# A change to a kernel

A Trainium2 kernel in raw Bass. Each change is traced through the code before it is run; then its result is given, and at the end why.

## The inputs

The reference program's inputs, by name, type and shape:

~~~text
x: float32 [2, 512, 256]
ctx_1024: float32 [2, 1024, 256]
mask_BxS2_if0: int32 [2, 1024]
g_xattn: float32 [4]
g_ffn: float32 [4]
L0_xattn_Wk: float32 [256, 256]
L0_xattn_bk: float32 [256]
L0_xattn_Wv: float32 [256, 256]
L0_xattn_bv: float32 [256]
L0_xattn_Wq: float32 [256, 256]
L0_xattn_bq: float32 [256]
L0_xattn_Woff: float32 [80, 256]
L0_xattn_boff: float32 [80]
L0_xattn_Wo: float32 [256, 256]
L0_xattn_bo: float32 [256]
L0_ffn_rhs: float32 [256, 256]
L1_xattn_Wq: float32 [16, 256, 8]
L1_xattn_Wk: float32 [16, 256, 8]
L1_xattn_Wv: float32 [16, 256, 8]
L1_xattn_Wo: float32 [128, 256]
L1_ffn_Wg: float32 [256, 8]
L1_ffn_bg: float32 [8]
L1_ffn_W1: float32 [8, 256, 1024]
L1_ffn_W2: float32 [8, 1024, 256]
L2_xattn_Wq: float32 [256, 256]
L2_xattn_bq: float32 [256]
L2_xattn_Wk: float32 [256, 256]
L2_xattn_bk: float32 [256]
L2_xattn_Wv: float32 [256, 256]
L2_xattn_bv: float32 [256]
L2_xattn_Wo: float32 [256, 256]
L2_xattn_bo: float32 [256]
L2_ffn_w1_w: float32 [1024, 256]
L2_ffn_w1_s: float32 [1024]
L2_ffn_w2_w: float32 [1024, 256]
L2_ffn_w2_s: float32 [1024]
L2_ffn_h1_w: float32 [1024, 1024]
L2_ffn_h1_s: float32 [1024]
L2_ffn_h2_w: float32 [1024, 1024]
L2_ffn_h2_s: float32 [1024]
L2_ffn_w3_w: float32 [256, 1024]
L2_ffn_w3_s: float32 [256]
L3_xattn_Wq: float32 [256, 32]
L3_xattn_bq: float32 [32]
L3_xattn_Wk: float32 [256, 32]
L3_xattn_bk: float32 [32]
L3_xattn_Wv: float32 [256, 32]
L3_xattn_bv: float32 [32]
L3_xattn_Wo: float32 [32, 256]
L3_xattn_bo: float32 [256]
L3_ffn_W_r: float32 [256, 256]
L3_ffn_W_k: float32 [256, 256]
L3_ffn_W_v: float32 [256, 256]
L3_ffn_mu_r: float32 [256]
L3_ffn_mu_k: float32 [256]
~~~

## The kernel

This version passes the check below. Parts that the changes do not touch are left out, as marked.

~~~python
from contextlib import ExitStack
import concourse.bass as bass
from concourse import mybir
F32 = mybir.dt.float32
BF16 = mybir.dt.bfloat16
F32R = mybir.dt.float32r
I32 = mybir.dt.int32
ALU = mybir.AluOpType
ACT = mybir.ActivationFunctionType
AX = mybir.AxisListType
P = 128
D = 256
DC = D // P
B = 2
S = 512
M = 1024
T = B * S
NT = T // P
QT = S // P
CT = B * M
NCT = CT // P
CH = 512
EPS_LN = 1e-5
MAGIC = 1.5 * 2.0**23
H0, HD0, NK = 16, 16, 5
HK = H0 * NK
LEFT = (-NK) // 2
WIN = 8
NWIN = 3
BACK = 5
ROWS = M + S + 8
ATT = {1: (16, 8, 256 ** -0.5), 2: (16, 16, 0.25), 3: (8, 4, 1.0 / float(32.0 ** 0.5))}
HG = 2
KT = M // P
PARTS = 2
PROD = 3
HALF_P = P // HG
SHIFT_ROWS = 2
SQ = 32
KQ_BUFS = 4
PROBS = 6
NGROUPS = {l: B * ATT[l][0] // HG for l in ATT}
GROUP0 = {l: sum(NGROUPS[i] for i in range(1, l)) for l in range(1, 5)}
EW = {l: ATT[l][0] * ATT[l][1] for l in ATT}
EC = {l: max(1, EW[l] // P) for l in ATT}
PREP0 = {l: sum(EC[i] * CT // CH for i in range(1, l)) for l in range(1, 5)}
QCH0 = {l: sum(EC[i] * T // CH for i in range(1, l)) for l in range(1, 5)}
GEN_STEPS = M // WIN - 1
GEN_LINKS = 10
def keys_and_queries(gi):
    return 16 * 2 * HG * (gi // KQ_BUFS + 1)
def cleared(l, g):
    return GROUP0[l] + l + g + 1
def contexts_read(l, g):
    return (GROUP0[l] + g) // 2 + 1 - (l - 1)
def chunk_rows(k):
    return chunk_of(k)[1]
def chunk_of(k):
    l = next(l for l in ATT if k < PREP0[l + 1])
    j = k - PREP0[l]
    return l, min(P, EW[l]), j // (CT // CH), j % (CT // CH)
LN_AT = {0: 0, 2: 1, 3: 2, 4: 3, 5: 4, 6: 5, 7: 6}
OUT_AT = {0: 0, 1: 1, 2: 2, 4: 3, 5: 4, 6: 5}
CTX_BANKS0 = {0: 0, 1: 2 * DC, 2: 2 * DC + 2 * EC[1], 3: 2 * DC + 2 * EC[1] + 2 * EC[2]}
HALVES = HG * QT * 2
# ... lines 66 to 72 stand in the diff
WEIGHT_SLOTS = (2, 6)
LN_HOLDS = {3: 8, 4: 60, 5: 22, 6: 12, 7: 16}
QUERY_HOLDS = {1: 16, 2: 20, 3: 22}
CTX_HOLD, UNIT_HOLD, MIX_HOLD = 14, 44, 22
COPY_SLOT = 1
CLEAR_SLOT = 1
CTX_SLOT = 4
XN0 = {s: s * NT for s in range(8)}
LATE_LOADS = 2 + 3 * 2 + 2 * 3
STORE_LAG = 3
PBUFS = 4
KCHUNKS = PREP0[4]
PREP_BANKS = (2, 3, 4, 5)
VW = sum(EW.values())
V0 = {l: sum(EW[i] for i in range(1, l)) for l in ATT}
RESTS = [0] * 6 + [1] * 3 + [2] * 6 + [1]
assert sum(RESTS) == KCHUNKS
KV_EARLY = (0, 1, 2, KT - 1)
LN0_BANKS = ((0, 1), (6, 7))
QT0_BANKS = ((6, 7), (0, 1))
FLAG_AT = QT
OUT0_BANKS = (6, 4)
TOKENS_AT_MAX, QUERY_AT_MAX, SPLIT_AT_MAX = 3, 7, 10
QT_BANKS = (0, 1, 6, 7)
KV_FIRST = QT + 2
KV_SEQ = [b * KT + i for b in range(B) for i in (0, KT - 1, *range(1, QT + 1))] + [b * KT + i for b in range(B) for i in range(QT + 1, KT - 1)]
assert KCHUNKS == 2 * NT == NCT
def schedule(l):
    steps, turns, u, total = [], 0, 0, NGROUPS[l] * HALVES
    batch = NGROUPS[l] // B
    finish = {}
    for b in range(B - 1):
        first = NGROUPS[l] * KT - LEAD // HG + 1
        assert first > (b + 1) * batch * KT + CTX_SLOT
        for i, step in enumerate([("heads", (b, c)) for c in range(EC[l])] + [("out", (b, i)) for i in range(2)]):
            finish[first + i] = step
        last = first + EC[l] + 2
        finish[last] = ("variance", b)
        finish[last + NORMAL_LAG] = ("normalise", b)
    def turn(kind, *what):
        nonlocal turns
        steps.append((kind, *what, turns))
        turns += 1
    def maxima(upto):
        nonlocal u
        while u < min(upto, total):
            turn("max", u)
            u += 1
            if l == 1 and u in (TOKENS_AT_MAX, QUERY_AT_MAX, SPLIT_AT_MAX):
                steps.append((("late tokens", "late query", "late split")[(TOKENS_AT_MAX, QUERY_AT_MAX, SPLIT_AT_MAX).index(u)],))
            if u % HALVES == 0:
                steps.append(("shift", u // HALVES - 1))
            if u <= LEAD and u % HG == 0:
                steps.append(("warm",))
    def context(g):
        turn("context", g)
        steps.append(("normal", *steps[-1][1:]))
    for g in range(NGROUPS[l]):
        for kt in range(KT):
            sl = g * KT + kt
            maxima(LEAD + HG * sl - sl % 2)
            if u == total and LEAD + HG * (sl - 1) >= total and sl not in finish:
                for _ in range(TAIL_HOLDS):
                    turn("hold")
            steps.append(("score", g, kt))
            maxima(LEAD + HG * sl)
            if sl % 2 and sl >= VALUES_LAG:
                steps.append(("values", (sl - VALUES_LAG) // KT, (sl - VALUES_LAG) % KT // 2))
            if kt == COPY_SLOT and g:
                steps.append(("copy", g - 1))
            if kt == CTX_SLOT and g and g % 2 == 0:
                context(g - 1)
            if sl in finish and finish[sl][0] in ("heads", "out"):
                turn(*finish[sl])
            elif sl in finish:
                steps.append(finish[sl])
    steps += [("values", NGROUPS[l] - 1, m) for m in range((KT - VALUES_LAG + 1) // 2, KT // 2)] + [("copy", NGROUPS[l] - 1)]
    context(NGROUPS[l] - 1)
    steps.append(("tokens", 0))
    for c in range(EC[l]):
        turn("heads", (B - 1, c))
    for i in range(2):
        turn("out", (B - 1, i))
    return steps
E_MOE, F_MOE = 8, 1024
FM = F_MOE // P
CAP = 176
SUB = CAP // 2
OVER = (T - 1) // CAP
SLOT_ROWS = -(-(E_MOE + OVER) * CAP // P) * P
UP_PER_BANK = CH // CAP
MOE_BUFS = 3
F_GLU = 1024
NF = F_GLU // P
GC = F_GLU
UP_FS = GC // (2 * DC * P)
UP_CHUNKS = NF // UP_FS
W3_CHUNKS = NF * D // GC
GLU_HALF = list(range(UP_CHUNKS + 2 * NF))
W3_FIRST = len(GLU_HALF)
GLU_ORDER = GLU_HALF[:-NF] + [W3_FIRST + i for i in range(W3_CHUNKS)] + GLU_HALF[-NF:] + GLU_HALF
GLU_RAW = 3
TOKENS_AT = NF // 2
GLU_CHUNKS = W3_FIRST + W3_CHUNKS
SCAN_EACH = -(-GLU_CHUNKS // E_MOE)
BF16_REST = 0xFFFF
BLOCKS = 3 * NF
def raw_loads(n):
    return len(range(n % GLU_RAW, GLU_CHUNKS, GLU_RAW)) + n // GLU_RAW + 1
def glu_half(n):
    return int(n >= len(GLU_HALF) + W3_CHUNKS)
def glu_blocks(n):
    c = GLU_ORDER[n]
    return glu_half(n) * BLOCKS + ((c + 1) * UP_FS if c < UP_CHUNKS else NF + c + 1 - UP_CHUNKS)
def glu_buffer(n):
    return sum(c < W3_FIRST for c in GLU_ORDER[:n]) % 2
def build(nc, io):
    with ExitStack() as ctx:
        def sb(name, shape, dt=F32):
            return ctx.enter_context(nc.sbuf_tensor(name, shape, dt))
        def sem(name):
            return ctx.enter_context(nc.semaphore(name))
        st_bank = [ctx.enter_context(nc.psum_tensor(f"st_bank{i}", [P, 2, CH], F32)) for i in range(2)]
        bank = [st_bank[i // 2][:, i % 2, :] for i in range(4)]
        bank += [ctx.enter_context(nc.psum_tensor(f"bank{i}", [P, CH], F32))[:, :] for i in range(4, 8)]
        kv_table = nc.dram_tensor("kv_table", [B, ROWS, 2 * D], F32).ap()
        kparts = {l: nc.dram_tensor(f"kparts{l}", [ATT[l][0] * ATT[l][1], PROD, CT], F32).ap() for l in ATT}
        qparts = {l: nc.dram_tensor(f"qparts{l}", [ATT[l][0] * ATT[l][1], PROD, T], F32).ap() for l in ATT}
        slot_in = nc.dram_tensor("slot_in", [SLOT_ROWS, D], F32).ap()
        slot_out = nc.dram_tensor("slot_out", [SLOT_ROWS, D], F32).ap()
        x = sb("x", [P, NT, D])
        xn = sb("xn", [P, NT, D])
        xnT = sb("xnT", [P, DC, T])
        with nc.sbuf_tensor("ctxT", [P, DC, CT], F32) as ctxT:
            pass
        g_x = [sb(f"g_x{i}", [P, DC, T], F32R) for i in range(2)]
# ... lines 209 to 211 left out
        identb = sb("identb", [P, P], BF16)
# ... lines 213 to 215 left out
        before = sb("before", [P, P], BF16)
# ... lines 217 to 232 left out
        class Region:
            def __init__(self, at=0):
                self.at = at
            def take(self, shape, dt=F32):
# ... lines 237 to 240 left out
                ap = arena[:, self.at:self.at + words]
                self.at += words
                assert self.at <= ARENA, self.at
# ... lines 244 to 284 left out
        qp_mm, qp_hi, qp_lo = sem("qp_mm"), sem("qp_hi"), sem("qp_lo")
# ... lines 286 to 290 left out
        st_mm, exp_ready, pv_mm, pv_done = sem("st_mm"), sem("exp_ready"), sem("pv_mm"), sem("pv_done")
# ... lines 292 to 321 left out
        w0kv_at = r.at
        a_w0kv = r.take([DC, 2 * D])
        a_bkv = r.take([2 * D])
        w0q_at = r.at
# ... lines 326 to 330 left out
        kv0_at = r.at
# ... lines 332 to 343 left out
        end_l0 = r.at
# ... lines 345 to 352 left out
        assert r3.at <= w0q_at
# ... lines 354 to 374 left out
        after_att = r.at
# ... lines 376 to 389 left out
        sums = [r.take([2 * E_MOE]) for _ in range(4)]
# ... lines 391 to 398 left out
        assert r.at <= after_att
        r = Region(GLU_WORDS)
        assert r.at >= after_att
# ... lines 402 to 417 left out
        assert r.at <= kv0_at + 4 * 2 * D
        i8xq, i8xT = r.take([NT, D], BF16), r.take([DC, T], BF16)
        i8xr, i8xsc, i8sc_bc = r.take([NT]), r.take([NT]), r.take([D])
        assert r.at <= kv0_at + 4 * 2 * D + NT * D
# ... lines 422 to 436 left out
        def bc(ap, shape):
            return ap.to_broadcast(shape)
# ... lines 439 to 460 left out
        def _(sp):
# ... lines 462 to 544 left out
            def load_rows(l, g, dst, src, cols):
                H, dh, _ = ATT[l]
                gi, h0 = GROUP0[l] + g, (g % (H // HG)) * HG
                for i in range(HG):
                    head = src[(h0 + i) * dh:(h0 + i + 1) * dh, :, cols].rearrange("d c t -> (d c) t")
                    at = i * HALF_P + SHIFT_ROWS
                    sp.dma_start(dst[at:at + PROD * dh].bitcast(F32), head).then_inc(kq_ld[gi % KQ_BUFS], 16)
# ... lines 552 to 558 left out
            def queries_load(l, g):
# ... lines 560 to 564 left out
                k = QCH0[l] + g % (ATT[l][0] // HG) * HG * ATT[l][1] // P * 2 + b
                sp.wait_ge(qp_st[k % 2], 16 * PARTS * (k // 2 + 1))
                load_rows(l, g, Qc[gi % KQ_BUFS], qparts[l], slice(b * S, (b + 1) * S))
            def shift_load(l, g):
                gi = GROUP0[l] + g
                sp.wait_ge(max_lo, gi + 1)
                for i in range(SHIFT_ROWS):
                    sp.dma_start(Qc[gi % KQ_BUFS][i:i + HALF_P + 1:HALF_P].bitcast(F32).rearrange("h (q n) -> h q n", q=QT),
# ... lines 573 to 637 left out
            for slots in (slot_in, slot_out):
                sp.dma_start(slots.rearrange("(p a) d -> p (a d)", p=P).rearrange("p (k d) -> p k d", d=D // 2),
                             bc(zero_row[:].unsqueeze(1), [P, SLOT_ROWS // P * 2, D // 2])).then_inc(slots_zeroed, 16)
# ... lines 641 to 651 left out
        def _(pool):
# ... lines 653 to 656 left out
            pool.tensor_copy(identb[:], ident[:]).then_inc(consts_ready, 1)
# ... lines 658 to 677 left out
            for n in range(2 * NT):
# ... lines 679 to 682 left out
                if n < NT:
                    pool.wait_ge(q0_ready, t // 2 + 1)
                    pool.tensor_tensor(a_prod[n % 2], a_win[n % NWIN], bc(a_q0[:, t, :].unsqueeze(1), [P, WIN, D]), ALU.mult).then_inc(prod_ready, 1)
                else:
                    pool.wait_ge(attw_ready, t + 1)
                    pool.tensor_tensor(by_row(a_prod[n % 2]).rearrange("p (h d) j -> p j h d", h=H0), a_win[n % NWIN].rearrange("p j (h d) -> p j h d", h=H0),
                                       bc(a_A[t % 3].rearrange("p h j -> p j h").unsqueeze(3), [P, WIN, H0, HD0]), ALU.mult).then_inc(prod_ready, 1)
            def shift_rows(l, g, shifts, contexts):
# ... lines 691 to 695 left out
                for h in range(HG):
                    ins = pool.memset(Qc[gi % KQ_BUFS][h * HALF_P:h * HALF_P + SHIFT_ROWS].bitcast(F32), 0.0)
# ... lines 698 to 701 left out
            def attention(l):
# ... lines 703 to 709 left out
                for step in schedule(l):
# ... lines 711 to 722 left out
                    elif step[0] == "normal" and step[1] < NGROUPS[l] - 1:
# ... lines 724 to 730 left out
                        ch.link(pool.tensor_tensor(rsum_p, sums[:, :, :, dh], bc(minus_one[:, 0:1].unsqueeze(2), [P, QT, 2 * HG]), ALU.pow))
                        pool.tensor_tensor(dst, sums[:, :, :, 0:dh], bc(rsum_p.unsqueeze(3), [P, QT, 2 * HG, dh]), ALU.mult).then_inc(norm_ready, 1)
# ... lines 733 to 762 left out
        def _(act):
# ... lines 764 to 874 left out
            for g in range(KQ_BUFS):
                if g:
                    act.activation(Kc[g], bc(onesf[:, 0:1], [P, M]), ACT.Copy, scale=-1.0)
                act.activation(Qc[g], bc(zero_row[:, 0:1], [P, CH]), ACT.Copy).then_inc(kq_clear, 1)
# ... lines 879 to 890 left out
            def q_store(l, k, i):
                n, j = min(P, EW[l]), k - QCH0[l]
                c, q = j // 2, j % 2
                act.wait_ge(qp_lo if i else qp_hi, k + 1)
                rows, copies = qparts[l][c * P:c * P + n, :, q * CH:(q + 1) * CH], 1 if i else PARTS
                act.dma_start(rows[:, PARTS:] if i else rows[:, 0:PARTS],
                              bc(qph[k % 2][i][0:n].bitcast(F32).unsqueeze(1), [n, copies, CH])).then_inc(qp_st[k % 2], 16)
            def query_part(l, j):
                n, k = min(P, EW[l]), QCH0[l] + j
# ... lines 900 to 908 left out
            def attention(l):
                H, dh, scale = ATT[l]
                n = min(P, EW[l])
                if l > 1:
                    for j in range(QCH0[l + 1] - QCH0[l]):
                        query_part(l, j)
                        if j >= 1:
                            q_store(l, QCH0[l] + j - 1, 1)
                    q_store(l, QCH0[l + 1] - 1, 1)
# ... lines 918 to 1016 left out
        def _(pe):
            def hold_clock(n, b):
                for _ in range(n):
                    pe.matmul(bank[b], identb[:], bc(identb[:].unsqueeze(1), [P, CH // P, P]), start=True, stop=True)
# ... lines 1021 to 1123 left out
            def out0_bias(b):
                for i in range(QT // 2):
                    pe.matmul(bank[OUT0_BANKS[b] + i], onesf[0:1, :], bc(bo0[:].unsqueeze(1), [1, 2, D]), start=True, stop=False)
# ... lines 1127 to 1133 left out
            for c in range(DC):
                for i in range(DC):
                    ins = pe.transpose(bank[c][:, 0:D // 2].bitcast(BF16)[:, i * P:(i + 1) * P], i8wq[:, i, c * P:(c + 1) * P], identb[:])
# ... lines 1137 to 1139 left out
            for i in range(DC):
                ins = pe.matmul(bank[OUT0_BANKS[0]][:, i * P:(i + 1) * P], bc(i8wsc[:, i:i + 1], [P, P]), ident[:], start=True, stop=True)
            ins.then_inc(i8_bc, 1)
            def i8_transposes(b):
                pe.wait_ge(i8_qT, DC)
                for t in range(b * QT, (b + 1) * QT):
                    pe.wait_ge(i8_xq, t + 1)
                    for c in range(DC):
                        ins = pe.transpose(bank[b * DC + c][:, 0:CH // 2].bitcast(BF16)[:, (t % QT) * P:(t % QT + 1) * P], i8xq[:, t, c * P:(c + 1) * P], identb[:])
# ... lines 1149 to 1157 left out
                        ins.then_inc(out_mm, 2)
            i8_transposes(0)
            i8_products(0)
            def ln_transposes(stage, batches=range(B)):
                transposes(xn, xnT_mm, 0, D, xn_ready, XN0[stage], batches)
            def query_product(l, j):
                n, k = min(P, EW[l]), QCH0[l] + j
                c, q = j // 2, j % 2
                pe.wait_ge(xnT_ready, LN_AT[2 * l] * 4 + (2 if j == 0 else 4))
                for i in range(DC):
                    ins = pe.matmul(bank[j][0:n, :], w[l]["q"][:, i, c * P:c * P + n], xnT[:, i, q * CH:(q + 1) * CH], start=(i == 0), stop=(i == DC - 1))
                ins.then_inc(qp_mm, 1)
            def attention(l):
                H, dh, _ = ATT[l]
                n = min(P, EW[l])
                stage = 2 * l
                if l > 1:
                    for j in range(QCH0[l + 1] - QCH0[l]):
                        query_product(l, j)
                    hold_clock(QUERY_HOLDS[l], 4)
                else:
                    hold_clock(QUERY_HOLDS[l], 1)
                    pe.wait_ge(x_ready, stage * NT)
                order = schedule(l)
                rotation = [step for step in order if step[0] in ("max", "context", "heads", "out", "hold")]
                def bank_read(place):
                    step = rotation[place - len(TURN_BANKS)]
                    kind, what = step[0], step[1]
                    if kind == "hold":
                        return max_fin, GROUP0[l] + 1
                    if kind == "max":
                        return max_red, GROUP0[l] * HALVES + what + 1
                    if kind == "heads":
                        return ctxT_ready, CTX_BANKS0[l] + what[0] * EC[l] + what[1] + 1
                    if kind == "out":
                        return x_ready, stage * NT + what[0] * QT + what[1] * 2 + 2
                    if what < NGROUPS[l] - 1:
                        return ctx_read, contexts_read(l, what)
                    return norm_ready, (GROUP0[l] + what) // 2 + 1
                def row_max(u, place):
                    g, hh, qt, half = u // HALVES, u % HG, u // (2 * HG) % QT, u // HG % 2
                    gi, rows = GROUP0[l] + g, slice(hh * HALF_P, (hh + 1) * HALF_P)
                    if u % HALVES == 0:
                        pe.wait_ge(kq_clear, cleared(l, g))
                        pe.wait_ge(kq_ld[gi % KQ_BUFS], keys_and_queries(gi))
                    if place >= len(TURN_BANKS):
                        pe.wait_ge(*bank_read(place))
                    pe.matmul(bank[TURN_BANKS[place % 3]], Qc[gi % KQ_BUFS][rows, qt * P:(qt + 1) * P], Kc[gi % KQ_BUFS][rows, half * CH:(half + 1) * CH],
                              start=True, stop=True).then_inc(max_mm, 1)
                def hold_bank(place):
                    pe.wait_ge(*bank_read(place))
                    rows = slice(place % 3 % HG * HALF_P, (place % 3 % HG + 1) * HALF_P)
                    pe.matmul(bank[TURN_BANKS[place % 3]], identb[rows], bc(identb[rows].unsqueeze(1), [HALF_P, CH // P, P]), start=True, stop=True)
                def score(g, kt):
                    gi = GROUP0[l] + g
                    sl = gi * KT + kt
                    if sl == GROUP0[l] * KT:
                        pe.wait_ge(qp_lo, QCH0[l + 1])
                    if kt == 0:
                        pe.wait_ge(shift_ld[gi % KQ_BUFS], 16 * SHIFT_ROWS * (gi // KQ_BUFS + 1))
                    if sl >= 2:
                        pe.wait_ge(exp_ready, sl - 1)
                    for hh in range(HG):
                        rows = slice(hh * HALF_P, (hh + 1) * HALF_P)
                        ins = pe.matmul(st_bank[sl % 2][:, hh, :], Kc[gi % KQ_BUFS][rows, kt * P:(kt + 1) * P], Qc[gi % KQ_BUFS][rows, :], start=True, stop=True)
                    ins.then_inc(st_mm, 1)
                def values(g, m):
                    gi = GROUP0[l] + g
                    b, h0 = g // (H // HG), (g % (H // HG)) * HG
                    sl = gi * KT + 2 * m
                    pe.wait_ge(exp_ready, sl + 2)
                    if m == 0:
                        pe.wait_ge(pv_evac, gi) if g else pe.wait_ge(pv_done, l)
                    for i in range(2):
                        for hh in range(HG):
                            tiles = prob[(sl + i) % PROBS][:, hh, :].rearrange("p (j a q) -> p a j q", a=2, q=P)
                            for a in range(2):
                                at = (a * HG + hh) * 32
                                ins = pe.matmul(bank[7][at:at + dh + 1, 0:D], vaug[l][:, b * KT + 2 * m + i, h0 + hh, :], tiles[:, a],
                                                start=(m == 0 and i == 0), stop=(m == KT // 2 - 1 and i == 1))
                    ins.then_inc(pv_mm, 1)
# ... lines 1239 to 1245 stand in the diff
                    pe.wait_ge(*bank_read(place))
                    turned = bank[TURN_BANKS[place % 3]].rearrange("p (t r e) -> p t r e", t=QT, r=2)
                    for i in range(2):
                        for j in range(QT // 2):
                            ins = pe.transpose(turned[:, 2 * j:2 * j + 2, i, :], pvs[i][:, j * P:(j + 1) * P], ident[:])
                    ins.then_inc(pv_tr, 1)
                def turn_heads(which, place):
                    b, c = which
                    pe.wait_ge(norm_ready, (GROUP0[l] + (b + 1) * NGROUPS[l] // B) // 2)
                    pe.wait_ge(*bank_read(place))
                    for q in range(QT):
                        ins = pe.transpose(bank[TURN_BANKS[place % 3]][0:n, q * P:(q + 1) * P], xn[:, b * QT + q, c * P:c * P + n], ident[:])
                    ins.then_inc(ctxT_mm, 1)
                def output(which, place):
                    b, i = which
                    pe.wait_ge(ctxT_ready, CTX_BANKS0[l] + (b + 1) * EC[l])
                    pe.wait_ge(*bank_read(place))
                    for j in range(2):
                        t = b * QT + 2 * i + j
                        o = bank[TURN_BANKS[place % 3]][:, j * D:(j + 1) * D]
                        for c in range(EC[l]):
                            ins = pe.matmul(o, xnT[0:n, c, t * P:(t + 1) * P], w[l]["o"][:, c, :], start=(c == 0), stop=(c == EC[l] - 1 and l == 1))
                        if l > 1:
                            ins = pe.matmul(o, onesf[0:1, :], w[l]["bo"][:], start=False, stop=True)
                        ins.then_inc(out_mm, 1)
                if l == 1:
                    pe.wait_ge(prepv_evac, NCT)
                for step in order:
                    if step[0] == "max":
                        row_max(*step[1:])
                    elif step[0] == "hold":
                        hold_bank(*step[1:])
                    elif step[0] == "warm":
                        warm()
                    elif step[0] == "score":
                        score(*step[1:])
                    elif step[0] == "values":
                        values(*step[1:])
                    elif step[0] == "context":
                        turn_context(*step[1:])
                    elif step[0] == "tokens":
                        ln_transposes(2 * l + 1, [step[1]])
                    elif step[0] == "late tokens":
                        ln_transposes(2, [1])
                    elif step[0] == "late query":
                        query_product(1, 1)
                    elif step[0] == "heads":
                        turn_heads(*step[1:])
                    elif step[0] == "out":
                        output(*step[1:])
            ln_transposes(2, [0])
            query_product(1, 0)
            i8_transposes(1)
            i8_products(1)
            attention(1)
            hold_clock(LN_HOLDS[3], 2)
            ln_transposes(3, [1])
            pe.wait_ge(xnT_ready, (LN_AT[3] + 1) * 4)
            pe.wait_ge(moe_small, 32)
            for t in range(NT):
                o = bank[6][:, t * E_MOE:(t + 1) * E_MOE]
                for i in range(DC):
                    ins = pe.matmul(o, xnT[:, i, t * P:(t + 1) * P], wg[:, i, :], start=(i == 0), stop=(i == DC - 1))
            ins.then_inc(lg_mm, 1)
            for l in (2, 3):
                o = bank[5][0:1, (l - 2) * D:(l - 1) * D]
                for c in range(EC[l]):
                    pe.matmul(o, w[l]["bv"][:, c:c + 1], w[l]["o"][:, c, :], start=(c == 0), stop=False)
                ins = pe.matmul(o, onesf[0:1, 0:1], w[l]["bo"][:], start=False, stop=True)
            ins.then_inc(prepv_mm, 1)
            pe.wait_ge(onehot_ready, 1)
            pe.wait_ge(consts_ready, 6)
            hots = onehot_b.rearrange("p t e -> p (t e)")
            pe.matmul(bank[7][:, 0:NT * E_MOE], before[:], hots, start=True, stop=False)
            for k in range(1, NT):
                pe.matmul(bank[7][:, k * E_MOE:NT * E_MOE], onesb[:], hots[:, 0:(NT - k) * E_MOE], start=False, stop=(k == NT - 1))
            pe.matmul(bank[4][:, 0:NT * E_MOE], onesb[:], hots, start=True, stop=True).then_inc(rank_mm, 1)
            pe.wait_ge(mask_ready, 1)
            pe.wait_ge(prepv_evac, NCT + 1)
            pe.matmul(bank[5][:, 0:NT * E_MOE], onesf[:], mskd.rearrange("p t e -> p (t e)"), start=True, stop=True).then_inc(den_mm, 1)
# ... lines 1326 to 1396 left out
            def gated_unit(low_weights):
                def split_products(out, weights, tokens, weights_stay, first, last):
                    pairs = [(0, 0), (0, 1)] + [(1, 0)] * low_weights
                    for i, (a, b) in enumerate(pairs):
# ... lines 1401 to 1403 left out
                for n, c in enumerate(GLU_ORDER):
# ... lines 1405 to 1409 left out
                    if c < UP_CHUNKS:
                        pe.wait_ge(tokens_split, (h + 1) * DC)
                        for i in range(UP_FS):
# ... lines 1413 to 1416 left out
                            for j in range(2):
                                for k in range(DC):
                                    at = (j * DC + k) * UP_FS * P + i * P
                                    ins = split_products(bank[2 * j + f % 2], [v[:, at:at + P] for v in wbuf], [v[:, k, h * CH:(h + 1) * CH] for v in g_x], True,
# ... lines 1421 to 1480 left out
        def _(dve):
# ... lines 1482 to 1552 left out
            def locations(b):
                return bc(a_loc[:, b * QT:(b + 1) * QT].unsqueeze(2), [P, QT, HK])
            def sample_mod(b):
                us, ps, ts, length = points[b], steps_ps[b], steps_sb[b], a_msum[:, b:b + 1]
                dve.wait_ge(off_mm, QT * (b + 1))
                ch.link(dve.tensor_tensor(by_tile(us), by_tile(us), bc(a_boff.unsqueeze(1), [P, QT, HK]), ALU.add))
# ... lines 1559 to 1600 left out
            def general(col, tiles, use):
# ... lines 1602 to 1605 left out
                for t in tiles:
# ... lines 1607 to 1612 left out
                    with dve.Fori(1, M // WIN) as s:
# ... lines 1614 to 1621 left out
                        step(dve.tensor_tensor(a_gW, bc(a_u[:, t, :].unsqueeze(2), [P, HK, WIN]), bc(a_gpos.unsqueeze(1), [P, HK, WIN]), ALU.subtract))
# ... lines 1623 to 1628 left out
            def more_scores(t, step, loaded, used):
                loaded()
                step(dve.tensor_tensor(gwin, gwin, bc(a_q0[:, t, :].unsqueeze(1), [P, WIN, D]), ALU.mult))
                used(scores0(gwin, S_hj[2]))
                step(dve.tensor_tensor(hkj(a_tmp), hkj(a_gW), bc(S_hj[2].unsqueeze(2), [P, H0, NK, WIN]), ALU.mult))
                step(dve.tensor_reduce(a_small[:, 0:HK], a_tmp, AX.X, ALU.add))
                step(dve.tensor_tensor(a_sc[:, t, :], a_sc[:, t, :], a_small[:, 0:HK], ALU.add))
            def more_context(t, step, loaded, used):
                step(dve.tensor_tensor(a_tmp, a_gW, bc(a_sc[:, t, :].unsqueeze(2), [P, HK, WIN]), ALU.mult))
                step(dve.tensor_reduce(a_A[0], a_tmp.rearrange("p (h k) j -> p h j k", h=H0), AX.X, ALU.add))
                loaded()
                step(dve.tensor_tensor(gwin.rearrange("p j (h d) -> p j h d", h=H0), gwin.rearrange("p j (h d) -> p j h d", h=H0),
                                       bc(a_A[0].rearrange("p h j -> p j h").unsqueeze(3), [P, WIN, H0, HD0]), ALU.mult))
# ... lines 1642 to 1646 left out
            def each_sample(per_head, b):
                return bc(per_head[:, rows_b[b]].unsqueeze(2), [P, QT * H0, NK])
            def weigh_scores(t):
                dve.wait_ge(w_ready, t + 1)
                return dve.tensor_tensor(hkj(a_tmp), hkj(a_W[:, t]), bc(S_hj[t % 2].unsqueeze(2), [P, H0, NK, WIN]), ALU.mult)
            def weigh(t):
# ... lines 1653 to 1656 left out
                return dve.tensor_tensor(tmp_hjk.rearrange("p h j k -> p h k j"), hkj(a_W[:, t]),
                                         bc(a_sc[:, t, :].rearrange("p (h k) -> p h k", h=H0).unsqueeze(3), [P, H0, NK, WIN]), ALU.mult)
# ... lines 1659 to 1785 left out
            def split_queries(l, first, last):
                n = min(P, EW[l])
                for j in range(first, last):
                    k = QCH0[l] + j
# ... lines 1790 to 1795 left out
                    ins.then_inc(qp_lo, 1)
# ... lines 1797 to 1799 left out
            def attention(l):
# ... lines 1801 to 1827 left out
                def normalise_context(g, place):
# ... lines 1829 to 1836 left out
                    dve.tensor_tensor(dst, turned[:, :, :, 0:dh], bc(rsum.unsqueeze(3), [P, QT, 2 * HG, dh]), ALU.mult).then_inc(norm_ready, 1)
                for step in schedule(l):
                    if step[0] == "late split":
                        split_queries(1, 1, 2)
                    elif step[0] == "max":
                        if step[1] == 8 and l > 1:
                            split_queries(l, 2, QCH0[l + 1] - QCH0[l])
# ... lines 1844 to 1870 left out
            ch.link(dve.tensor_tensor(lgs, lg, bc(bg.unsqueeze(1), [P, NT, E_MOE]), ALU.add))
            ch.link(dve.tensor_reduce(lgm, lgs, AX.X, ALU.max))
            dve.tensor_tensor(lgs, lgs, bc(lgm, [P, NT, E_MOE]), ALU.subtract).then_inc(lg_exp_in, 1)
# ... lines 1874 to 1884 left out
            ch.link(dve.tensor_tensor(lge, lge, bc(lgz, [P, NT, E_MOE]), ALU.mult))
            ch.link(dve.tensor_reduce(lgm, lge, AX.X, ALU.max))
            ch.link(dve.tensor_tensor(lgs, lge, bc(lgm, [P, NT, E_MOE]), ALU.is_ge))
            ch.link(dve.tensor_tensor(lgs, lgs, bc(first_best.unsqueeze(1), [P, NT, E_MOE]), ALU.mult))
            ch.link(dve.tensor_reduce(idx2, lgs, AX.X, ALU.max))
            dve.tensor_tensor(onehot_b, lgs, bc(idx2, [P, NT, E_MOE]), ALU.is_equal).then_inc(onehot_ready, 1)
            ch.link(dve.tensor_tensor(lgs, lgs, bc(idx2, [P, NT, E_MOE]), ALU.is_equal))
# ... lines 1892 to 1894 left out
            ch.link(dve.tensor_tensor(over_cmp, bc(counts.unsqueeze(1), [P, OVER, E_MOE]), limits, ALU.is_gt))
# ... lines 1896 to 1902 left out
            for src, dst in ((rank, rank_tok), (bc(unit_base.unsqueeze(1), [P, NT, E_MOE]), base_tok), (bc(over_base.unsqueeze(1), [P, NT, E_MOE]), over_tok)):
# ... lines 1904 to 1915 left out
            ch.link(dve.tensor_tensor(gate, mskd, bc(den.unsqueeze(1), [P, NT, E_MOE]), ALU.mult))
# ... lines 1917 to 2016 left out
            def gated_unit(low_weights):
# ... lines 2018 to 2024 left out
                for n, c in enumerate(GLU_ORDER):
# ... lines 2026 to 2119 left out
~~~

## The check

Each version is built for the chip and then run in the instruction-level simulator with its race detector on. The run must end, and the outputs must be finite and agree with the reference within bounds. A version can fail by a data race, a semaphore race, a deadlock, NaN or inf, wrong values, a read of memory that it has not written, or a refusal by the build. The simulator fills memory that was never written with NaN and refuses most reads of bytes that still belong to an earlier tile.

## Change 1, to the kernel above

~~~diff
--- before.py
+++ after.py
@@ -66,7 +66,7 @@
 LEAD = HALVES + 12
 VALUES_LAG = 3
 TAIL_HOLDS = 2
-LEAD_HOLDS = 6
+LEAD_HOLDS = 8
 TURN_BANKS = (4, 5, 6)
 NORMAL_LAG = 4
 WEIGHTS_AT = 4
@@ -1239,7 +1239,9 @@
                 def warm():
                     pe.wait_ge(pv_done, l)
                     for _ in range(LEAD_HOLDS):
-                        pe.matmul(bank[7][:, D:2 * D], identb[0:HALF_P], bc(identb[0:HALF_P].unsqueeze(1), [HALF_P, D // P, P]), start=True, stop=True)
+                        for hh in range(HG):
+                            at = D + hh * P
+                            pe.matmul(bank[7][:, at:at + P], identb[hh * HALF_P:(hh + 1) * HALF_P], identb[hh * HALF_P:(hh + 1) * HALF_P], start=True, stop=True)
                 def turn_context(g, place):
                     gi = GROUP0[l] + g
                     pe.wait_ge(pv_evac, gi + 1)
~~~

### Trace

1. Hunk one: `LEAD_HOLDS = 6` becomes `8`; the only printed use is the loop in `warm()`. Hunk two: in `warm()`, one matmul per pass from `identb[0:HALF_P]`, N = D = 256, into `bank[7][:, D:2 * D]`, becomes two. For `hh` in 0, 1 they read `identb[hh * 64:(hh + 1) * 64]` and write `bank[7][:, at:at + P]` with `at` = 256 or 384. No semaphore or tag changes.

2. Operand shapes. Stationary is [64, 128] bf16, moving is [64, 128] bf16, and the output is [128, 128] fp32 at columns 256:384 or 384:512 of a 512-column bank. The output stays within one 2 KiB bank and ends at column 512. Both operands start at partition 0 or at partition 64, which are legal row positions. `hold_bank` already slices `identb` at both, so the build has no reason here to refuse.

3. Source data. `pool.tensor_copy(identb[:], ident[:]).then_inc(consts_ready, 1)` fills all 128 partitions, so rows 64:128 are written too. PE used the full tile earlier in `pe.transpose(..., identb[:])`, before `attention(1)`. No unwritten bytes are read.

4. When `warm` runs. HALVES = 2*4*2 = 16, so LEAD = 28. At g = 0, kt = 0, `maxima(LEAD + HG * sl - sl % 2)` runs u up to 28, and `if u <= LEAD and u % HG == 0` appends a warm at u = 2, 4, ..., 28. That makes 14 warms per layer, all before the first `score`. Later u exceeds 28, so no further warm follows. Each now issues 16 matmuls.

5. Can the new writes hurt the context sums in bank 7? `values` writes `bank[7][at:at + dh + 1, 0:D]`, columns 0:256, and its first step comes at sl = 3, after every warm. The warm's `start=True` clears bits over the whole bank on the quadrants written, but no accumulation is open there yet. At a layer change, `pe.wait_ge(pv_done, l)` still heads `warm`, ahead of the first write. The columns touched are the same 256:512 as before. That suspicion is closed.

6. Neighbours in the PE queue. Before the first warm come `row_max` u = 0 (rows 0:64, bank 4) and u = 1 (rows 64:128, bank 5). After it comes u = 2 (rows 0:64, bank 6). These banks differ from bank 7, so adjacent row tiles write different banks at the seams.

7. Inside the warm. First pass: hh = 0 uses array rows 0-63 and writes bank 7, all four quadrants; hh = 1 uses array rows 64-127 and writes bank 7, all four quadrants. A middle pass (i = 4) and the last (i = 7) do the same alternation. Is anything ordering the two? There is no semaphore between them; they stand back to back on one queue. The Trainium skill's TensorE page says matmuls on distinct row groups run concurrently, starting about 4 ns apart, while 128 columns take more than 50 ns. In-order starts and ends therefore leave nearly the whole streams overlapping.

8. Do the disjoint columns save it? The PSUM page of the Trainium skill says different row tiles cannot access the same bank at the same time, and that software must synchronise them. It reports a collision for two row tiles writing one bank and quadrant, and separately says that a different address in the same bank and quadrant still collides. Columns 256:384 and 384:512 are in one bank, on the same partitions, so the conflict stands.

9. Contrast with existing pairs. `score` alternates the same two row halves but writes `st_bank[sl % 2][:, hh, :]`, one bank per hh. Successive `row_max` turns rotate through `TURN_BANKS[place % 3]`. The old `warm` stayed on rows 0:64 throughout, so its repeats formed a single row tile and queue order was enough. The new loop is the place where two row tiles meet in one bank with nothing ordering them.

10. Other outcomes. No waits or increments move, so a deadlock or semaphore race has no source. The written values are never read in the printed lines (`values` results lie in columns 0:256), so wrong numbers would not be the first sign. `LEAD_HOLDS` = 8 only lengthens the stretch.

11. Weighing: the unordered pair occurs in the first warm of layer 1, at u = 2, on every schedule. The forecast is a PSUM bank conflict between the two row tiles in bank 7, reported as a data race. The remaining doubt is whether the detector tracks row tiles of one engine.

Verdict before the run: it fails with a data race (chance of passing: 9 in 100).

### Result

The version failed with a data race.

~~~text
PsumBankConflict: PSUM bank conflict (core 0): PE WRITE(bank7) and the earlier PE WRITE(bank7) both use PSUM bank 7, partitions 0-31, and nothing orders them: the earlier instruction is PE instruction #282 and engine PE is only synchronized with PE instructions through #263. PSUM collision: two Tensor Engine matmuls from different row tiles (stationary operands at SBUF partitions 0 and 64, tiling mode 64x128) write the same PSUM bank quadrant (partitions 0-127 and 0-127) without ordering. The PE array runs different row tiles of one tiling mode concurrently; on trn2 this is NRT error 1004 (PSUM_COLLISION) at 4 or more fp32 columns per matmul and silently wrong sums at 1-2 columns.
Prior Instruction I-4574 :  PE Matmult wait:S[pv_done]>=1 out=[dt.float32@bank7_set+256:[[512, 128], [1, 128]]] in=[dt.bfloat16@identb_set:[[128, 64], [1, 128]], dt.bfloat16@identb_set:[[128, 64], [1, 128]]] start_tensor_calc=True stop_tensor_calc=True tile_size=(64, 128) tile_position=(0, 0) 
Current Instruction I-4575 :  PE Matmult out=[dt.float32@bank7_set+384:[[512, 128], [1, 128]]] in=[dt.bfloat16@identb_set+8192:[[128, 64], [1, 128]], dt.bfloat16@identb_set+8192:[[128, 64], [1, 128]]] start_tensor_calc=True stop_tensor_calc=True tile_size=(64, 128) tile_position=(64, 0) 
~~~

## Trying a fix

Steps 7 and 8 hold: I-4574 and I-4575 are the `hh` = 0 and `hh` = 1 matmuls at bank offsets 256 and 384, tile positions (0, 0) and (64, 0). A repair must give each row half its own quadrants of `bank[7]`.

~~~diff
--- before.py
+++ after.py
@@ -1242,5 +1242,6 @@
                         for hh in range(HG):
                             at = D + hh * P
-                            pe.matmul(bank[7][:, at:at + P], identb[hh * HALF_P:(hh + 1) * HALF_P], identb[hh * HALF_P:(hh + 1) * HALF_P], start=True, stop=True)
+                            rows = slice(hh * HALF_P, (hh + 1) * HALF_P)
+                            pe.matmul(bank[7][rows, at:at + P], identb[rows, 0:HALF_P], identb[rows], start=True, stop=True)
                 def turn_context(g, place):
                     gi = GROUP0[l] + g
~~~

With 64 stationary columns, `hh` = 0 writes partitions 0-63 and `hh` = 1 writes 64-127, in every pass and every warm, so the two row tiles never share a quadrant. Counts and waits stay as they are. The risks are a detector that keys row tiles on the whole bank, and a later full-row write of bank 7 that meets the smaller tiles. The message names quadrants, which favours a pass. Chance of passing: 83 in 100.

The patched version passed the check.

The pass confirms that the check accepts two row tiles in one bank on separate quadrants; it was not run on a chip. The patch cures the fault, with both row halves and `LEAD_HOLDS = 8` kept. It gives up half of the stationary columns: each matmul loads 64, not 128. "must give each row half its own quadrants" is too strong: a semaphore wait between the two matmuls would also order them.

## Why change 1 failed

The deciding rule is that different row tiles of one tiling mode may not write one bank quadrant without ordering; it comes from the Trainium skill's PSUM page and from the message. One PE queue gives in-order starts and ends, which do not keep two row tiles from overlapping. Before the change `warm()` used `identb[0:HALF_P]` alone, a single row tile, so queue order was enough.

On a chip. A chip would be harmed: at 128 columns the page and the message give error 1004. Not run on a chip.

The trace in hindsight. Steps 7 and 8 decided it, and both hold. Recounts hold: LEAD = 16 + 12 = 28, warms at u = 2 to 28 make 14, 8 × 2 = 16 matmuls each, and 128 / 2.4 is about 53 ns. Step 10 rests partly on left-out evacuation lines, as its "in the printed lines" admits. The first result settles step 11's doubt: the detector does track row tiles of one engine. That the pair is in the very first warm is not named by the message, though `pv_done` at 1 fits layer 1.

To carry over. When a change alternates matmuls between partition halves of the operands, check that each row half writes its own PSUM bank, or at least its own quadrants of one, or that a wait separates them; disjoint columns and one PE queue are not enough.
